# A change to a kernel

A Trainium2 kernel in raw Bass. Each change is traced through the code before it is run; then its result is given, and at the end why.

## The inputs

From the reference program:

~~~python
kernel_name = 'mk_gps_d1_gnn_r8_8e0326'
~~~

The reference program's inputs, by name, type and shape:

~~~text
x: float32 [384, 1024]
src: int32 [6528]
dst: int32 [6528]
edge_type_5: int32 [6528]
L0_gnn_edge_type_weights: float32 [4]
L0_gnn_wq: float32 [1024, 1024]
L0_gnn_bq: float32 [1024]
L0_gnn_wk: float32 [1024, 1024]
L0_gnn_bk: float32 [1024]
L0_gnn_wv: float32 [1024, 1024]
L0_gnn_bv: float32 [1024]
L0_gnn_wiq: float32 [1024, 1024]
L0_gnn_biq: float32 [1024]
L0_gnn_wik: float32 [1024, 1024]
L0_gnn_bik: float32 [1024]
L0_gnn_wiv: float32 [1024, 1024]
L0_gnn_biv: float32 [1024]
L0_gnn_wo: float32 [1024, 1024]
L0_gnn_bo: float32 [1024]
L0_mix_Wqkv: float32 [1024, 3072]
L0_mix_W1: float32 [64, 64]
L0_mix_b1: float32 [64]
L0_mix_W2: float32 [64, 1]
L0_mix_b2: float32 [1]
L0_mix_Wout: float32 [1024, 1024]
L0_mix_bout: float32 [1024]
L0_ffn_q_node_w: float32 [15, 1024]
L0_ffn_q_node_b: float32 [15]
L0_ffn_q_w1: float32 [16, 1024, 64]
L0_ffn_q_b1: float32 [16, 64]
L0_ffn_q_w2: float32 [16, 64, 1024]
L0_ffn_q_b2: float32 [16, 1024]
L0_ffn_k_node_w: float32 [15, 1024]
L0_ffn_k_node_b: float32 [15]
L0_ffn_k_w1: float32 [16, 1024, 64]
L0_ffn_k_b1: float32 [16, 64]
L0_ffn_k_w2: float32 [16, 64, 1024]
L0_ffn_k_b2: float32 [16, 1024]
L0_ffn_v_node_w: float32 [15, 1024]
L0_ffn_v_node_b: float32 [15]
L0_ffn_v_w1: float32 [16, 1024, 64]
L0_ffn_v_b1: float32 [16, 64]
L0_ffn_v_w2: float32 [16, 64, 1024]
L0_ffn_v_b2: float32 [16, 1024]
~~~

## The kernel

This version passes the check below. Parts that the changes do not touch are left out, as marked.

~~~python
from contextlib import ExitStack
import concourse.bass as bass
from concourse import mybir
F32 = mybir.dt.float32
F32R = mybir.dt.float32r
BF16 = mybir.dt.bfloat16
I32 = mybir.dt.int32
ALU = mybir.AluOpType
ACT = mybir.ActivationFunctionType
AX_X = mybir.AxisListType.X
P = 128
N = 384
D = 1024
NT = N // P
KT = D // P
MB = 256
GROUPS = D // MB
DH = 64
HG = MB // DH
# ... lines 20 to 26 left out
C_BQKV, C_BIQ, C_BIK, C_BIV, C_B1, C_MB1, C_MB2, C_ETW, C_NB = 0, 24, 32, 40, 48, 72, 73, 74, 78
C_ZERO = C_NB + 48
PP = C_ZERO + 2
U_GNN = 6 * GROUPS
U_OUT = U_GNN + 3 * GROUPS
# ... lines 32 to 44 left out
class Index:
    def __init__(self, base, it=None, step=0):
        self.base, self.it, self.step = base, it, step
    def __add__(self, k):
        return Index(self.base + k, self.it, self.step)
    def value(self, times=1, plus=0):
        fixed = self.base * times + plus
        return fixed if self.it is None else self.it * (self.step * times) + fixed
    def slot(self, k):
        assert self.step % k == 0
        return self.base % k
    def turn(self, k):
        assert self.step % k == 0
        return Index(self.base // k, self.it, self.step // k)
# ... lines 59 to 62 left out
        self.base, self.it, self.per = self.n, it, per
# ... lines 64 to 70 left out
def fill_of(n):
    late = n.base >= U_FFN
    return Index(2 * n.base + PRE + (LN_FILLS - 2 * GROUPS if late else 0), n.it, 2 * n.step)
# ... lines 74 to 77 left out
def t_gnn(g, h, t):
    return Index(T_GNN0 + 12 * g.base + 3 * h + t, g.it, 12 * g.step)
# ... lines 80 to 86 left out
def pv_gnn(g, h):
    return Index(PV_GNN0 + 4 * g.base + h, g.it, 4 * g.step)
PV_NODE = PV_GNN0 + 4 * GROUPS
PV_SEL = PV_NODE + 2
def s_of(kind, g, h, t):
    return Index((0 if kind == "mix" else 12 * GROUPS) + 12 * g.base + 3 * h + t, g.it, 12 * g.step)
# ... lines 93 to 99 left out
def program(nc, x, wstream, ecols, pp_in, table, w1m, w2m, bo, bout, nodes, b2, out):
    with ExitStack() as ctx:
# ... lines 102 to 118 left out
        T_X, T_Q, T_K, T_V = 0, KT, 2 * KT, 3 * KT
# ... lines 120 to 187 left out
        g_full = sem("g_full")
        g_hi = sem("g_hi")
        g_free = sem("g_free")
        s_full = sem("s_full")
        e_in = sem("e_in")
        e_done = sem("e_done")
# ... lines 194 to 196 left out
        o_full = sem("o_full")
# ... lines 198 to 235 left out
        def _(pool):
# ... lines 237 to 282 left out
            def split_lo(n):
                pool.wait_ge(w_hi_ready, n + 1)
                nc.gpsimd.tensor_tensor(flat(w_lo[n % 2][:, :, :]), raw[:, n % 2, :], flat(w_hi[n % 2][:, :, :]),
                                        ALU.subtract).then_inc(w_lo_pool, 1)
            def split_mix(c):
                both = slice(2 * c, 2 * c + 2)
                own.done(nc.gpsimd.tensor_copy(oTm_hi[:, both, :], o_acc[:, both, :]))
                nc.gpsimd.tensor_tensor(oTm_lo[:, both, :], o_acc[:, both, :], oTm_hi[:, both, :],
                                        ALU.subtract).then_inc(split_done, 1)
            def split_gnn(gi):
                pool.wait_ge(o_free, pv_gnn(Index(gi), HG - 1).value(1, 2))
# ... lines 294 to 305 left out
            split_lo(U_GNN + 4)
            split_mix(2)
            split_mix(3)
            for n in (U_GNN + 5, U_GNN + 7, U_GNN + 8, U_GNN + 10, U_GNN + 11):
                split_lo(n)
# ... lines 311 to 317 left out
            split_lo(U_OUT + 1)
            split_gnn(1)
            split_gnn(2)
            pool.wait_ge(g_full, fill_of(Index(U_OUT)).value())
            pool.dma_start(node_raw[:, :, :], nodes).then_inc(node_in, 16)
            pool.dma_start(b2_raw01[:, :, :], b2[:, 0:2, :]).then_inc(b2_in, 16)
            pool.wait_ge(o_free, pv_gnn(Index(GROUPS - 1), HG - 1).value(1, 2))
            pool.dma_start(b2_raw2[:, :], b2[:, 2, :]).then_inc(b2_in, 16)
            split_gnn(3)
            pool.wait_ge(e_done, 3 + S_FFN0)
            own.done(nc.gpsimd.memset(neg_leaf[:, :], -BIG))
            own.done(nc.gpsimd.affine_select(out=neg_leaf[:, :], in_=neg_leaf[:, :], compare_op=ALU.is_ge, fill=0.0,
                                             base=0, pattern=[[1, D]], channel_multiplier=-DH))
            nc.gpsimd.affine_select(out=neg_leaf[:, :], in_=neg_leaf[:, :], compare_op=ALU.is_ge, fill=0.0,
                                    base=DH - 1, pattern=[[-1, D]], channel_multiplier=DH).then_inc(leaf_ready, 1)
            nc.gpsimd.memset(nsel[:, :], 0.0).then_inc(leaf_ready, 1)
        @block.scalar
        def _(act):
# ... lines 336 to 338 left out
            def split_hi(n):
                s = n.slot(2)
                act.wait_ge(raw_in[s], n.turn(2).value(16, 16))
                if n.it is None and U_OUT + 6 <= n.base <= U_FFN:
                    act.wait_ge(wo_full, WO_END[n.base - U_OUT - 6])
                elif not (n.it is None and n.base < 2):
                    act.wait_ge(g_full, fill_of(n + -1).value())
                nc.scalar.activation(flat(w_hi[s][:, :, :]), raw[:, s, :], ACT.Copy).then_inc(w_hi_ready, 1)
            def take_T(n, hi, tile, bias, func=ACT.Identity, tiles=(0, 1)):
                for m in tiles:
# ... lines 349 to 358 left out
            def take_K(n, m, col):
                act.wait_ge(g_full, (fill_of(n) + m).value(1, 1))
                for a, r in enumerate((low, high)):
                    if col is None:
                        ins = nc.scalar.activation(k_st[r, m, a, :], g_bank[m][r, 0:N], ACT.Copy)
                    else:
                        ins = nc.scalar.activation(k_st[r, m, a, :], g_bank[m][r, 0:N], ACT.Identity,
                                                   bias=pp[r, col + m:col + m + 1])
                ins.then_inc(g_hi, 1)
            def take_Q(n, m, col):
                act.wait_ge(g_full, (fill_of(n) + m).value(1, 1))
                for to_own in (True, False):
                    for a, r in enumerate((low, high)):
                        to = r if to_own else (high, low)[a]
                        if col is None:
                            ins = nc.scalar.activation(q_st[to, m, a, :], g_bank[m][r, 0:N], ACT.Copy)
                        else:
                            ins = nc.scalar.activation(q_st[to, m, a, :], g_bank[m][r, 0:N], ACT.Identity,
                                                       bias=pp[r, col + m:col + m + 1])
                ins.then_inc(g_hi, 1)
            def take_V(n, half):
                act.wait_ge(g_full, (fill_of(n) + half).value(1, 1))
                t0, nt = (0, 2) if half == 0 else (2, 1)
                nc.scalar.activation(v_hi[:, t0:t0 + nt],
                                     g_bank[half][:, 0:nt * MB].rearrange("p (t h d) -> p t h d", h=HG, d=DH),
# ... lines 384 to 390 left out
            def take_norm(fill0, t):
                for j in range(2):
                    act.wait_ge(g_full, fill0 + 2 * t + j + 1)
                    nc.scalar.activation(act_hi[:, 4 * j:4 * j + 4, t * P:(t + 1) * P],
# ... lines 395 to 402 left out
            def exps(kind, g, h, tiles=range(NT)):
                for t in tiles:
                    q = s_of(kind, g, h, t)
                    s = q.slot(PR)
                    act.wait_ge(e_in, q.value(1, 1))
                    tile = p_ring[:, s, :]
                    if kind == "gnn":
                        ins = nc.scalar.activation(tile, tile, ACT.Exp, bias=nbias[:, s:s + 1], scale=-1.0,
                                                   accum_out=esum[:, s:s + 1])
                    else:
                        c = HG * t + h
                        ins = nc.scalar.activation(tile, s_bank[q.slot(3)][:, 0:N], ACT.Exp, bias=nbias[:, s:s + 1],
                                                   scale=alpha[:, c:c + 1], accum_out=esum[:, s:s + 1])
                    ins.then_inc(e_done, 1)
            def take_pT(tile_of, tiles=range(NT)):
                for t in tiles:
                    f = tile_of(t)
                    act.wait_ge(t_full, f.value(1, 1))
                    nc.scalar.activation(pT_hi[:, :, t * P:(t + 1) * P],
                                         t_bank[f.slot(2)][:, 0:N].rearrange("p (m n) -> p m n", n=P),
                                         ACT.Copy).then_inc(t_hi, 1)
            def take_o(g, h, o):
                act.wait_ge(o_full, o.value(1, 1))
                to, far = ((low, high), (high, low))[h % 2]
                nc.scalar.activation(o_acc[to, 2 * g.base + h // 2, :], o_bank[far, 0:N], ACT.Copy).then_inc(o_half, 1)
# ... lines 428 to 432 left out
            def tanh_row(g):
                act.wait_ge(t_full, t_mix(g, 0).value(1, 1))
                nc.scalar.activation(row_e[:, :], t_bank[0][0:HG, 0:N], ACT.Tanh, bias=halfb2[0:HG, :],
                                     scale=0.5).then_inc(t_hi, 1)
            def exp_row(g):
                act.wait_ge(row_v, g.value(2, 1))
                nc.scalar.activation(row_e[:, :], row_e[:, :], ACT.Exp, bias=rowneg[0:HG, :], scale=0.5,
                                     accum_out=rowsum[0:HG, :]).then_inc(row_a_sem, 1)
            def take_alpha(g):
                act.wait_ge(t_full, t_mix(g, 1).value(1, 1))
                nc.scalar.activation(alpha, t_bank[1][:, 0:NT * HG], ACT.Copy).then_inc(t_hi, 1)
                act.wait_ge(t_hi, t_mix(g, 1).value(1, 1))
            def take_chain(u, m):
                take_T(Index(chain_unit(u)), act_hi, Index(T_Q + 2 * u), Index(C_BQKV + 2 * u), tiles=(m,))
            split_hi(Index(U_K0))
# ... lines 448 to 455 left out
            split_hi(Index(U_A0))
# ... lines 457 to 460 left out
            for m in range(2):
                take_K(Index(U_K0), m, None)
            act.wait_ge(half_ready, 1)
            hidden(Index(0), 0)
            split_hi(Index(U_Q0))
# ... lines 466 to 470 left out
            split_hi(Index(mix_v(0)))
            take_Q(Index(U_Q0), 0, None)
            take_alpha(Index(0))
            take_Q(Index(U_Q0), 1, None)
            def head_step(g, h, n, take):
                def tile(t):
                    return t_mix(g, 2 + 3 * h + t)
                take_pT(tile, (0, 1))
                if h < HG - 1:
                    exps("mix", g, h + 1, (0,))
                take_pT(tile, (2,))
                split_hi(n + 1)
                if h < HG - 1:
                    exps("mix", g, h + 1, (1, 2))
                take(0)
                take_o(g, h, pv_mix(g, h))
            for gi in range(GROUPS):
                g = Index(gi)
                n = Index(mix_v(gi))
                more = gi < GROUPS - 1
                u = 1 + 3 * gi
                split_hi(n + 1)
                if gi:
                    exps("mix", g, 0)
                    take_V(n, 0)
                else:
                    take_V(n, 0)
                    exps("mix", g, 0)
                take_V(n, 1)
                for h in range(HG):
                    def take(m):
                        if more and h == 2:
                            take_K(n + 3, m, None)
                        elif more:
# ... lines 505 to 507 left out
                        elif h == 2:
                            take_K(n + 3, m, C_BIK)
                        else:
                            take_Q(n + 4, m, C_BIQ)
                    if (gi, h) == (2, 1):
                        act.wait_ge(table_set, 16)
                    head_step(g, h, n + (1 + h), take)
                    if more and h == HG - 1:
                        hidden(g + 1, 0)
                    take(1)
                if more:
                    hidden(g + 1, 1)
                    split_hi(n + 6)
                    tanh_row(g + 1)
                    take_Q(n + 5, 0, None)
# ... lines 523 to 558 stand in the diff
            nc.scalar.activation(flat(node_hi[:, :, :]), flat(node_raw[:, :, :]), ACT.Copy).then_inc(node_hi_ready, 1)
            split_hi(Index(U_OUT + 5))
            split_hi(Index(U_OUT + 6))
            split_hi(Index(U_OUT + 7))
            late = fill_of(Index(U_FFN)).value() - LN_FILLS
            norm(x1, 1, 0)
            norm(x1, 1, 1)
            take_norm(late, 0)
            split_hi(Index(U_FFN))
# ... lines 568 to 572 left out
            def first_linear(f, n, tile):
                split_hi(n + 1)
# ... lines 575 to 579 left out
            for f in range(3):
# ... lines 581 to 585 left out
                if f < 2:
                    with act.Fori(0, 2) as it:
                        for s in range(2):
                            n = Index(U_FFN + 8 * f + 4 + s, it, 2)
                            second_bias(f, n, bass.ds(Index(MB * s, it, 2 * MB).value(), MB))
                            split_hi(n + 1)
                            take_T(n, qf_hi if f == 0 else kf_hi, Index(2 * s, it, 4), None)
            for u in range(GROUPS):
# ... lines 594 to 596 left out
                if u < GROUPS - 1:
                    split_hi(n + 1)
                for half in range(2):
                    take_N(n, half, vf_hi, cols)
            for t in range(NT):
                q = S_FFN0 + t
                act.wait_ge(e_in, q + 1)
                nc.scalar.activation(pf_ring[:, t, :], s_bank[q % 3][:, 0:N], ACT.Exp, bias=nbias[:, t:t + 1],
                                     scale=FFN_SCALE, accum_out=esum[:, t:t + 1]).then_inc(e_done, 1)
# ... lines 606 to 611 left out
        def _(dve):
            own = Steps(dve, dve_step)
            V = nc.vector
            for c, (s, k) in enumerate(((g_free, 2), (e_done, 3), (t_free, 2), (o_free, 1))):
                V.memset(small[:, 153 + c:154 + c], 0.0).then_inc(s, k)
            def split_lo(n):
                s = n.slot(2)
                dve.wait_ge(w_hi_ready, n.value(1, 1))
                V.tensor_tensor(flat(w_lo[s][:, :, :]), raw[:, s, :], flat(w_hi[s][:, :, :]), ALU.subtract) \
                 .then_inc(w_lo_ready, 1)
            low, high = slice(0, DH), slice(DH, P)
            def g_hi_wait(f):
                late = f.base >= fill_of(Index(U_OUT)).value()
                dve.wait_ge(g_hi, (f + (-2 * GROUPS if late else 0)).value(1, 1))
            def take_T(n, hi, lo, tile, bias, tiles=(0, 1)):
                for m in tiles:
# ... lines 628 to 643 left out
            def take_V(n, half):
                g_hi_wait(fill_of(n) + half)
                t0, nt = (0, 2) if half == 0 else (2, 1)
                V.tensor_tensor(v_lo[:, t0:t0 + nt],
                                g_bank[half][:, 0:nt * MB].rearrange("p (t h d) -> p t h d", h=HG, d=DH),
                                v_hi[:, t0:t0 + nt], ALU.subtract).then_inc(g_free, 1)
            def take_K(n, m, col):
                g_hi_wait(fill_of(n) + m)
                for a, (r, other) in enumerate(((low, high), (high, low))):
                    if col is None:
                        ins = V.tensor_tensor(k_st[other, m, a, :], g_bank[m][r, 0:N], k_st[r, m, a, :], ALU.subtract)
                    else:
                        ins = V.scalar_tensor_tensor(k_st[other, m, a, :], g_bank[m][r, 0:N],
                                                     pp[r, col + m:col + m + 1], k_st[r, m, a, :],
                                                     ALU.add, ALU.subtract)
                ins.then_inc(g_free, 1)
            def take_Q(n, m, col):
                g_hi_wait(fill_of(n) + m)
                for a, r in enumerate((low, high)):
                    if col is None:
                        ins = V.tensor_tensor(q_lo[r, m, a, :], g_bank[m][r, 0:N], q_st[r, m, a, :], ALU.subtract)
                    else:
                        ins = V.scalar_tensor_tensor(q_lo[r, m, a, :], g_bank[m][r, 0:N], pp[r, col + m:col + m + 1],
                                                     q_st[r, m, a, :], ALU.add, ALU.subtract)
                ins.then_inc(g_free, 1)
            def join(g, h, o):
                dve.wait_ge(o_half, o_turn(o))
                r = (low, high)[h % 2]
                k = 2 * g.base + h // 2
                V.tensor_tensor(o_acc[r, k, :], o_bank[r, 0:N], o_acc[r, k, :], ALU.add).then_inc(o_free, 1)
# ... lines 674 to 687 left out
            def take_norm(fill0, t):
                for j in range(2):
                    g_hi_wait(Index(fill0 + 2 * t + j))
                    at = act_lo[:, 4 * j:4 * j + 4, t * P:(t + 1) * P]
                    V.tensor_tensor(at, g_bank[j][:, :].rearrange("p (k n) -> p k n", n=P),
                                    act_hi[:, 4 * j:4 * j + 4, t * P:(t + 1) * P], ALU.subtract).then_inc(g_free, 1)
            def normalise(ring, q, slot):
                dve.wait_ge(e_done, q.value(1, 4))
# ... lines 696 to 698 left out
            def maxima(kind, g, h, tiles=range(NT)):
                for t in tiles:
                    q = s_of(kind, g, h, t)
                    s = q.slot(PR)
                    dve.wait_ge(s_full, q.value(1, 1))
                    src = s_bank[q.slot(3)][:, 0:N]
                    if kind == "gnn":
                        V.memset(esum[:, s:s + 1], 0.0)
                        V.tensor_tensor_reduce(out=p_ring[:, s, :], in0=src, in1=mask8[:, t, :], scale=-ATT_SCALE,
                                               scalar=TTR_START, op0=ALU.add, op1=ALU.min,
                                               accum_out=nbias[:, s:s + 1]).then_inc(e_in, 1)
                    else:
                        c = HG * t + h
                        own.done(V.reduce_max(nbias[:, s:s + 1], src, AX_X))
                        V.tensor_tensor(nbias[:, s:s + 1], nbias[:, s:s + 1], nalpha[:, c:c + 1], ALU.mult) \
                         .then_inc(e_in, 1)
            def normals(kind, g, h, tiles=range(NT)):
                for t in tiles:
                    q = s_of(kind, g, h, t)
                    normalise(p_ring, q, q.slot(PR))
            def take_pT(tile_of, tiles=range(NT)):
                for t in tiles:
                    f = tile_of(t)
                    dve.wait_ge(t_hi, f.value(1, 1))
                    cols = slice(t * P, (t + 1) * P)
                    V.tensor_tensor(pT_lo[:, :, cols], t_bank[f.slot(2)][:, 0:N].rearrange("p (m n) -> p m n", n=P),
                                    pT_hi[:, :, cols], ALU.subtract).then_inc(t_free, 1)
# ... lines 726 to 735 left out
            def row_max(g):
                dve.wait_ge(t_hi, t_mix(g, 0).value(1, 1))
                V.reduce_max(rowneg[0:HG, :], row_e[:, :], AX_X).then_inc(t_free, 1)
                dve.wait_ge(t_free, t_mix(g, 0).value(1, 3))
                V.tensor_scalar(rowneg[0:HG, :], rowneg[0:HG, :], -0.5, None, ALU.mult).then_inc(row_v, 1)
            def row_third(g):
                dve.wait_ge(row_a_sem, g.value(1, 1))
                own.done(V.reciprocal(rowinv[0:HG, :], rowsum[0:HG, :]))
                V.tensor_scalar(row_e[:, :], row_e[:, :], rowinv[0:HG, :], ATT_SCALE, ALU.mult, ALU.mult) \
                 .then_inc(row_v, 1)
            def take_alpha(g):
                dve.wait_ge(t_hi, t_mix(g, 1).value(1, 1))
                V.tensor_scalar(nalpha, t_bank[1][:, 0:NT * HG], -1.0, None, ALU.mult).then_inc(t_free, 1)
                dve.wait_ge(t_free, t_mix(g, 1).value(1, 3))
            def take_chain(u, m):
                take_T(Index(chain_unit(u)), act_hi, act_lo, Index(T_Q + 2 * u), Index(C_BQKV + 2 * u), tiles=(m,))
            def add_bias(t):
                own.done(V.tensor_tensor(y_acc[:, t, :], y_acc[:, t, :], bo_b[:, :], ALU.add))
            def add_out(n, half):
                cols = slice((n.base - U_OUT) * MB, (n.base - U_OUT + 1) * MB)
                dve.wait_ge(g_full, (fill_of(n) + half).value(1, 1))
                t0, nt = (0, 2) if half == 0 else (2, 1)
                at = y_acc[:, t0:t0 + nt, cols]
                V.tensor_tensor(at, at, g_bank[half][:, 0:nt * MB].rearrange("p (t m) -> p t m", m=MB),
                                ALU.add).then_inc(g_free, 1)
# ... lines 761 to 765 left out
            split_lo(Index(U_K0))
# ... lines 767 to 769 left out
            V.tensor_scalar(halfb2[0:HG, :], pp[0:HG, C_MB2:C_MB2 + 1], 0.5, None, ALU.mult).then_inc(half_ready, 1)
# ... lines 771 to 776 left out
            split_lo(Index(U_A0))
# ... lines 778 to 788 left out
            take_K(Index(U_K0), 0, None)
            key_tile(3)
            take_K(Index(U_K0), 1, None)
            split_lo(Index(U_Q0))
# ... lines 793 to 798 left out
            split_lo(Index(mix_v(0)))
# ... lines 800 to 802 left out
            take_Q(Index(U_Q0), 0, None)
            take_alpha(Index(0))
            key_tile(9)
            take_Q(Index(U_Q0), 1, None)
            for c in range(10, KEY_TILES):
                key_tile(c)
            for gi in range(GROUPS):
                g = Index(gi)
                n = Index(mix_v(gi))
                more = gi < GROUPS - 1
                u = 1 + 3 * gi
                if gi == 0:
                    split_lo(n + 1)
                    take_V(n, 0)
                    maxima("mix", g, 0)
                    take_V(n, 1)
                    normals("mix", g, 0)
                else:
                    maxima("mix", g, 0)
                    split_lo(n + 1)
                    normals("mix", g, 0)
                    take_V(n, 0)
                    take_V(n, 1)
                for h in range(HG):
                    def take(m):
                        if more and h == 2:
                            take_K(n + 3, m, None)
                        elif more:
# ... lines 831 to 833 left out
                        elif h == 2:
                            take_K(n + 3, m, C_BIK)
                        else:
                            take_Q(n + 4, m, C_BIQ)
                    def tile(t):
                        return t_mix(g, 2 + 3 * h + t)
                    if (gi, h) == (3, 0):
                        dve.wait_ge(edge_out, 16 * ET)
                    take_pT(tile, (0, 1))
                    if h < HG - 1:
                        maxima("mix", g, h + 1, (0, 1))
                    take_pT(tile, (2,))
                    if h < HG - 1:
                        maxima("mix", g, h + 1, (2,))
                        normals("mix", g, h + 1, (0,))
                    split_lo(n + (2 + h))
                    take(0)
                    if h < HG - 1:
                        normals("mix", g, h + 1, (1, 2))
                    join(g, h, pv_mix(g, h))
                    take(1)
                if more:
                    row_max(g + 1)
                    split_lo(n + 6)
                    take_Q(n + 5, 0, None)
                    row_third(g + 1)
# ... lines 860 to 908 stand in the diff
                own.done(V.tensor_tensor(x1[:, t, cols], y_acc[:, t, cols], wo_bank[c][t][:, :], ALU.add))
            split_lo(Index(U_OUT + 3))
            own.done(V.tensor_tensor(bo_b[:, :], bo_b[:, :], bout_b[:, :], ALU.add))
            add_out(Index(U_OUT + 2), 0)
            split_lo(Index(U_OUT + 4))
            add_out(Index(U_OUT + 2), 1)
            add_out(Index(U_OUT + 3), 0)
            split_lo(Index(U_OUT + 5))
            add_out(Index(U_OUT + 3), 1)
            dve.wait_ge(g_free, fill_of(Index(U_OUT + 4)).value(1, 2))
# ... lines 919 to 923 left out
            split_lo(Index(U_OUT + 6))
# ... lines 925 to 929 left out
            split_lo(Index(U_OUT + 7))
# ... lines 931 to 940 left out
            split_lo(Index(U_FFN))
# ... lines 942 to 961 left out
            def first_linear(f, n, tile):
                split_lo(n + 1)
# ... lines 964 to 977 left out
            for f in range(3):
# ... lines 979 to 986 left out
                if f < 2:
                    with dve.Fori(0, 2) as it:
                        for s in range(2):
# ... lines 990 to 992 left out
                            split_lo(n + 1)
                            out_hi, out_lo = ((qf_hi, qf_lo), (kf_hi, kf_lo))[f]
                            take_T(n, out_hi, out_lo, Index(2 * s, it, 4), None)
            for u in range(GROUPS):
# ... lines 997 to 999 left out
                if u < GROUPS - 1:
                    split_lo(n + 1)
                for half in range(2):
                    take_N(n, half, vf_hi, vf_lo, cols)
            for t in range(NT):
                q = S_FFN0 + t
                dve.wait_ge(s_full, q + 1)
                own.done(V.reduce_max(nbias[:, t:t + 1], s_bank[q % 3][:, 0:N], AX_X))
                V.tensor_scalar(nbias[:, t:t + 1], nbias[:, t:t + 1], -FFN_SCALE, None, ALU.mult).then_inc(e_in, 1)
# ... lines 1009 to 1021 left out
        def _(pe):
# ... lines 1023 to 1028 left out
            def unit_ready(n):
                if n.it is None and n.base in ON_POOL:
                    pe.wait_ge(w_lo_pool, lo_turn(n.base) + 1)
                else:
                    pe.wait_ge(w_lo_ready, n.value(1, lo_turn(n.base) + 1 - n.base))
            def taken(f):
                pe.wait_ge(g_free, f.value(1, 2))
            def gemm_T(n, src_hi, src_lo, k0=0, tiles=(0, 1), after=None, halfway=None, at_start=None,
                       at_end=None, between=None):
                s = n.slot(2)
                for m in tiles:
# ... lines 1040 to 1044 left out
                    for k in range(KT):
# ... lines 1046 to 1056 left out
                        if halfway and k == (KT // 2 - 1 if not at_start else KT - 1):
                            halfway()
                        if between:
                            between(m, k)
# ... lines 1061 to 1063 left out
            def gemm_N(n, src_hi, src_lo, k0, half, after=None, halfway=None, at_end=None, between=None):
# ... lines 1065 to 1068 left out
                for t in ((0, 1), (2,))[half]:
                    out = g_bank[half][:, (t % 2) * MB:(t % 2) * MB + MB]
                    c = slice(t * P, (t + 1) * P)
                    for k in range(KT):
# ... lines 1073 to 1079 left out
                        if halfway and (k, t) == ((KT - 1, 0), (KT // 2 - 1, 2))[half]:
                            halfway()
                        if between:
                            between(t, k)
# ... lines 1084 to 1087 left out
                pe.wait_ge(ln_a, NT * n + t + 1)
                for j in range(2):
                    pe.wait_ge(g_free, fill0 + 2 * t + j + 1)
                    for k in range(4 * j, 4 * j + 4):
                        last = nc.tensor.transpose(g_bank[j][:, k % 4 * P:(k % 4 + 1) * P], nat[:, t, k * P:(k + 1) * P],
                                                   ident[:, :])
                    last.then_inc(g_full, 1)
            def head_scores(kind, g, h):
# ... lines 1096 to 1102 stand in the diff
                    mm(out, q_lo[:, m, a, c], k_st[:, m, a, :], start=False, stop=True).then_inc(s_full, 1)
            def head_T(kind, g, h, tile_of, tiles):
                for t in tiles:
                    q, f = s_of(kind, g, h, t), tile_of(t)
                    pe.wait_ge(p_ready, q.value(1, 1))
                    pe.wait_ge(t_free, f.value(1, 1))
                    for m in range(NT):
                        last = nc.tensor.transpose(t_bank[f.slot(2)][:, m * P:(m + 1) * P],
                                                   p_ring[:, q.slot(PR), m * P:(m + 1) * P], ident[:, :])
                    last.then_inc(t_full, 1)
            def head_out(h, last_tile, o):
                pe.wait_ge(t_free, last_tile.value(1, 3))
                pe.wait_ge(o_free, o.value(1, 1))
                todo = [(m, p) for m in range(NT) for p in (pT_hi, pT_lo)]
                for c, (m, p) in enumerate(todo):
                    last = mm(o_bank[:, 0:N], v_st[:, m, h, :, :].rearrange("p a d -> p (a d)"), p[:, m, :],
                              start=c == 0, stop=c == len(todo) - 1)
                last.then_inc(o_full, 1)
            def key_tiles(c):
                if c == 0:
                    pe.wait_ge(key_ready, 1)
                if c >= 3:
                    pe.wait_ge(key_free, c - 2)
                for j in range(min(4, ET - 4 * c)):
                    e = 4 * c + j
# ... lines 1128 to 1146 stand in the diff
                for c, (w, a) in enumerate(todo):
                    last = mm(o_bank[:, 0:N], w[:, (DH, 0)[a]:(DH, 0)[a] + P], k_st[:, m, a, :],
                              start=c == 0, stop=c == len(todo) - 1)
                last.then_inc(o_full, 1)
            def score_row(g):
                pe.wait_ge(o_free, pv_hid(g, 1).value(1, 2))
                pe.wait_ge(t_free, t_mix(g, 0).value(1, 1))
                for m in range(2):
                    last = mm(t_bank[0][0:HG, 0:N], w2bd[:, m, :], hid[:, m, :], start=m == 0, stop=m == 1)
                last.then_inc(t_full, 1)
            def weights_T(g):
                pe.wait_ge(row_v, g.value(2, 2))
                pe.wait_ge(t_free, t_mix(g, 1).value(1, 1))
                for t in range(NT):
                    last = mm(t_bank[1][:, t * HG:(t + 1) * HG], row_e[:, t * P:(t + 1) * P], ident[0:HG, 0:HG],
# ... lines 1162 to 1166 left out
            taken(fill_of(Index(U_K0)))
            first = Index(0)
            def in_K(m, k):
                if (m, k) in ((0, 6), (1, 2), (1, 6)):
                    key_tiles(((0, 6), (1, 2), (1, 6)).index((m, k)))
            def in_A(m, k):
                if (m, k) in ((0, 2), (0, 7), (1, 4)):
                    key_tiles(3 + ((0, 2), (0, 7), (1, 4)).index((m, k)))
                if (m, k) == (0, 4):
                    pe.wait_ge(w1_ready, 2)
                    taken(fill_of(Index(U_K0)))
                    hidden_layer(first, 0)
                if (m, k) == (1, 1):
                    taken(fill_of(Index(U_K0)) + 1)
# ... lines 1181 to 1183 left out
            def in_Q(m, k):
                if (m, k) in ((0, 2), (0, 7), (1, 4)):
                    key_tiles(6 + ((0, 2), (0, 7), (1, 4)).index((m, k)))
                if (m, k) == (1, 2):
                    weights_T(first)
# ... lines 1189 to 1191 left out
            gemm_T(Index(U_K0), act_hi, act_lo, T_X, between=in_K)
            gemm_T(Index(U_A0), act_hi, act_lo, T_X, between=in_A)
            gemm_T(Index(U_Q0), act_hi, act_lo, T_X, between=in_Q)
            for gi in range(GROUPS):
                g = Index(gi)
                n = Index(mix_v(gi))
                more = gi < GROUPS - 1
                source = [T_X] * 4 if more else [T_X, T_X, T_K, T_Q]
                if gi:
                    taken(fill_of(n + -1) + 1)
                    head_scores("mix", g, 0)
                    gemm_N(n, act_hi, act_lo, T_X, 0)
                else:
                    taken(fill_of(Index(U_Q0)) + 1)
                    gemm_N(n, act_hi, act_lo, T_X, 0, between=in_V)
                    pe.wait_ge(key_free, KEY_TILES)
                    head_scores("mix", g, 0)
                gemm_N(n, act_hi, act_lo, T_X, 1)
                for h in range(HG):
                    def tile(t):
                        return t_mix(g, 2 + 3 * h + t)
                    def first_half(m, k):
                        if k == 1 and h < HG - 1:
                            head_scores("mix", g, h + 1)
                        if k == 3:
                            head_T("mix", g, h, tile, (2,))
# ... lines 1218 to 1223 stand in the diff
                    if (gi, h) == (3, 3):
                        taken(fill_of(Index(chain_unit(3))) + 1)
                    head_T("mix", g, h, tile, (0, 1))
                    gemm_T(unit, act_hi, act_lo, source[h], tiles=(0,), between=first_half)
                    if h == 0:
                        taken(fill_of(n) + 1)
                    head_out(h, tile(2), pv_mix(g, h))
                    gemm_T(unit, act_hi, act_lo, source[h], tiles=(1,), between=second_half)
                if more:
                    def row_half(m, k):
                        if (m, k) == (0, 1):
                            taken(fill_of(n + 3) + 1)
                            hidden_layer(g + 1, 1)
                        if (m, k) == (0, 4):
                            score_row(g + 1)
                        if (m, k) == (1, 6):
# ... lines 1240 to 1265 stand in the diff
            def node_scores(c, end):
                for k in range(KT):
                    for a, b in ((node_hi, act_hi), (node_hi, act_lo), (node_lo, act_hi)):
                        last = mm(s_bank[0][0:48, c], a[:, k, :], b[:, k, c], start=k == 0 and b is act_hi and a is node_hi,
                                  stop=k == KT - 1 and a is node_lo)
                if end:
                    last.then_inc(o_full, 1)
            def wo_tile(c, kh, t, between=None):
                n = Index(U_OUT + GROUPS + 2 * c + kh)
# ... lines 1275 to 1280 left out
                for k in range(4):
# ... lines 1282 to 1286 left out
                    if between:
                        between(k)
# ... lines 1289 to 1304 left out
            wo_tile(1, 1, 2, between=first_norm).then_inc(wo_full, 1)
# ... lines 1306 to 1313 left out
            for f in range(3):
# ... lines 1315 to 1327 left out
                for u in range(GROUPS):
# ... lines 1329 to 1334 left out
                    if u:
                        gemm_T(n, act_hi, act_lo, after=leaf_mask)
                    else:
                        gemm_T(n, act_hi, act_lo, tiles=(0,), halfway=leaf_tiles, after=leaf_mask,
                               at_start=node_tiles if f == 0 else None)
                        gemm_T(n, act_hi, act_lo, tiles=(1,), after=leaf_mask)
                first = Index(U_FFN + 8 * f + 4)
                with pe.Fori(0, 2) as it:
                    for s in range(2):
                        n = first + s
                        n = Index(n.base, it, 2)
# ... lines 1346 to 1358 left out
                        if f < 2:
                            gemm_T(n, h_hi, h_lo, after=bias_T, at_end=lambda: taken(fill_of(n)))
                        else:
                            for half in range(2):
                                gemm_N(n, h_hi, h_lo, 0, half, after=bias_N, at_end=lambda: taken(fill_of(n)))
            end = fill_of(Index(UNITS))
            for t in range(NT):
                q = S_FFN0 + t
                c = slice(t * P, (t + 1) * P)
                pe.wait_ge(e_done, q + 1)
                product(s_bank[q % 3][:, 0:N], [((qf_hi[:, k, c], qf_lo[:, k, c]), (kf_hi[:, k, :], kf_lo[:, k, :]))
                                                for k in range(KT)]).then_inc(s_full, 1)
# ... lines 1371 to 1377 left out
            taken(end)
# ... lines 1379 to 1388 left out
def kernel(**inputs):
# ... lines 1390 to 1398 left out
    def rows(w):
        return np.ascontiguousarray(w.reshape(-1, P).T)
    def grouped(k, q, v):
        return [m[g] for g in range(GROUPS) for m in (k, q, v)]
    gnn = {k: arr("L0_gnn_" + k) for k in ("wq", "wk", "wv", "wiq", "wik", "wiv", "wo")}
    t = {k: units(w.T) for k, w in gnn.items()}
# ... lines 1405 to 1408 left out
    mix = {0: mk[0], U_Q0: mq[0]}
    for g in range(GROUPS):
        mix[mix_v(g)] = mv_[g]
        if g < GROUPS - 1:
            mix[mix_v(g) + 3], mix[mix_v(g) + 5] = mk[g + 1], mq[g + 1]
    for u, w in enumerate(list(t["wq"]) + list(t["wk"]) + list(t["wv"])):
        mix[chain_unit(u)] = w
    stream = [mix[n] for n in range(U_GNN)]
    stream += grouped(t["wik"], t["wiq"], t["wiv"])
    stream += list(units(arr("L0_mix_Wout"))) + list(halves(gnn["wo"].T))
# ... lines 1419 to 1436 left out
    ecols = np.stack([arr(n).reshape(ET, P).T for n in ("src", "dst", "edge_type_5")], axis=1)
# ... lines 1438 to 1451 left out
    for name, a in arrays.items():
        arrays[name] = a = np.ascontiguousarray(a)
        args[name] = nc.dram_tensor(f"{name}_dram", a.shape, mybir.dt.from_np(a.dtype), kind="ExternalInput").ap()
    args["table"] = nc.dram_tensor("edge_table", (N * N, 1), F32).ap()
    args["out"] = nc.dram_tensor("out_dram", (N, D), F32, kind="ExternalOutput").ap()
# ... lines 1457 to 1459 left out
~~~

## The check

Each version is built for the chip and then run in the instruction-level simulator with its race detector on. The run must end, and the outputs must be finite and agree with the reference within bounds. A version can fail by a data race, a semaphore race, a deadlock, NaN or inf, wrong values, a read of memory that it has not written, or a refusal by the build. The simulator fills memory that was never written with NaN and refuses most reads of bytes that still belong to an earlier tile.

## Change 1, to the kernel above

~~~diff
--- before.py
+++ after.py
@@ -523,36 +523,48 @@
                     exp_row(g + 1)
                     take_alpha(g + 1)
                     take_Q(n + 5, 1, None)
-            for gi in range(GROUPS):
-                g = Index(gi)
+            exps("gnn", Index(0), 0)
+            for gi in range(GROUPS + 1):
+                g, last = Index(gi), Index(gi - 1)
                 n = Index(U_GNN + 3 * gi + 2)
-                more = gi < GROUPS - 1
-                exps("gnn", g, 0)
+                def tile(h):
+                    return lambda t: t_gnn(g, h, t)
+                def last_tile(t):
+                    return t_gnn(last, HG - 1, t)
+                if gi:
+                    take_pT(last_tile, (0, 1))
+                    if gi < GROUPS:
+                        take_Q(n + -1, 1, C_BIQ + 2 * gi)
+                    take_pT(last_tile, (2,))
+                if gi == GROUPS:
+                    take_o(last, HG - 1, pv_gnn(last, HG - 1))
+                    break
                 split_hi(n + 1)
+                if gi:
+                    exps("gnn", g, 0)
+                    take_o(last, HG - 1, pv_gnn(last, HG - 1))
+                exps("gnn", g, 1)
                 take_V(n, 0)
-                exps("gnn", g, 1)
+                take_pT(tile(0))
                 take_V(n, 1)
+                split_hi(n + 2)
                 act.wait_ge(split_done, gi + 1)
-                take_pT(lambda t: t_gnn(g, 0, t))
+                take_o(g, 0, pv_gnn(g, 0))
+                take_pT(tile(1), (0, 1))
+                if gi < GROUPS - 1:
+                    take_K(n + 1, 0, C_BIK + 2 * (gi + 1))
+                take_pT(tile(1), (2,))
                 exps("gnn", g, 2)
-                split_hi(n + 2)
-                take_o(g, 0, pv_gnn(g, 0))
-                take_pT(lambda t: t_gnn(g, 1, t))
+                take_o(g, 1, pv_gnn(g, 1))
+                if gi < GROUPS - 1:
+                    take_K(n + 1, 1, C_BIK + 2 * (gi + 1))
+                split_hi(n + 3)
+                take_pT(tile(2), (0, 1))
                 exps("gnn", g, 3)
-                if more:
-                    act.wait_ge(s_full, s_of("gnn", g, 3, 2).value(1, 1))
-                    for m in range(2):
-                        take_K(n + 1, m, C_BIK + 2 * (gi + 1))
-                take_o(g, 1, pv_gnn(g, 1))
-                take_pT(lambda t: t_gnn(g, 2, t))
-                split_hi(n + 3)
-                if more:
+                take_pT(tile(2), (2,))
+                take_o(g, 2, pv_gnn(g, 2))
+                if gi < GROUPS - 1:
                     take_Q(n + 2, 0, C_BIQ + 2 * (gi + 1))
-                take_o(g, 2, pv_gnn(g, 2))
-                take_pT(lambda t: t_gnn(g, 3, t))
-                if more:
-                    take_Q(n + 2, 1, C_BIQ + 2 * (gi + 1))
-                take_o(g, 3, pv_gnn(g, 3))
             split_hi(Index(U_OUT + 3))
             split_hi(Index(U_OUT + 4))
             act.wait_ge(node_in, 16)
@@ -860,49 +872,60 @@
                     take_alpha(g + 1)
                     take_Q(n + 5, 1, None)
             dve.wait_ge(table_in, 16)
-            for gi in range(GROUPS):
-                g = Index(gi)
+            maxima("gnn", Index(0), 0)
+            normals("gnn", Index(0), 0)
+            for gi in range(GROUPS + 1):
+                g, last = Index(gi), Index(gi - 1)
                 n = Index(U_GNN + 3 * gi + 2)
                 more = gi < GROUPS - 1
-                maxima("gnn", g, 0)
+                def tile(h):
+                    return lambda t: t_gnn(g, h, t)
+                def last_tile(t):
+                    return t_gnn(last, HG - 1, t)
                 if gi:
-                    join(Index(gi - 1), HG - 1, pv_gnn(Index(gi - 1), HG - 1))
-                normals("gnn", g, 0)
+                    take_pT(last_tile, (0, 1))
+                    if gi < GROUPS:
+                        take_Q(n + -1, 1, C_BIQ + 2 * gi)
+                        maxima("gnn", g, 0)
+                    take_pT(last_tile, (2,))
+                if gi == GROUPS:
+                    join(last, HG - 1, pv_gnn(last, HG - 1))
+                    break
                 split_lo(n + 1)
+                if gi:
+                    normals("gnn", g, 0)
+                    join(last, HG - 1, pv_gnn(last, HG - 1))
+                maxima("gnn", g, 1)
                 take_V(n, 0)
-                maxima("gnn", g, 1)
+                take_pT(tile(0))
+                normals("gnn", g, 1)
                 take_V(n, 1)
-                normals("gnn", g, 1)
-                take_pT(lambda t: t_gnn(g, 0, t))
+                join(g, 0, pv_gnn(g, 0))
+                take_pT(tile(1), (0, 1))
                 maxima("gnn", g, 2)
-                normals("gnn", g, 2)
-                join(g, 0, pv_gnn(g, 0))
-                if not more:
+                if more:
+                    take_K(n + 1, 0, C_BIK + 2 * (gi + 1))
+                else:
                     dve.wait_ge(resid_in, 16 * (NT + 2))
                     add_out(n + 1, 0)
-                take_pT(lambda t: t_gnn(g, 1, t))
+                take_pT(tile(1), (2,))
+                normals("gnn", g, 2)
+                join(g, 1, pv_gnn(g, 1))
                 maxima("gnn", g, 3)
                 if more:
-                    for m in range(2):
-                        take_K(n + 1, m, C_BIK + 2 * (gi + 1))
+                    take_K(n + 1, 1, C_BIK + 2 * (gi + 1))
+                else:
+                    add_out(n + 1, 1)
+                take_pT(tile(2), (0, 1))
                 normals("gnn", g, 3)
-                if not more:
-                    add_out(n + 1, 1)
-                join(g, 1, pv_gnn(g, 1))
-                take_pT(lambda t: t_gnn(g, 2, t))
-                if not more:
-                    split_lo(n + 3)
+                take_pT(tile(2), (2,))
+                join(g, 2, pv_gnn(g, 2))
                 if more:
                     take_Q(n + 2, 0, C_BIQ + 2 * (gi + 1))
                 else:
+                    split_lo(n + 3)
                     add_out(n + 2, 0)
-                join(g, 2, pv_gnn(g, 2))
-                take_pT(lambda t: t_gnn(g, 3, t))
-                if more:
-                    take_Q(n + 2, 1, C_BIQ + 2 * (gi + 1))
-                else:
                     add_out(n + 2, 1)
-            join(Index(GROUPS - 1), HG - 1, pv_gnn(Index(GROUPS - 1), HG - 1))
             def add_wo(c, t):
                 dve.wait_ge(wo_full, ((2, 3, 4), (5, 6, 8))[c][t])
                 cols = slice(c * 512, (c + 1) * 512)
@@ -1096,7 +1119,10 @@
                 m, a = h // 2, h % 2
                 for t in range(NT):
                     q = s_of(kind, g, h, t)
-                    pe.wait_ge(e_done, q.value(1, 1))
+                    if kind == "mix" or (g.base, h) == (0, 0):
+                        pe.wait_ge(e_done, q.value(1, 1))
+                    else:
+                        pe.wait_ge(e_in, q.value(1, -2))
                     c = slice(t * P, (t + 1) * P)
                     out = s_bank[q.slot(3)][:, 0:N]
                     mm(out, q_st[:, m, a, c], k_st[:, m, a, :], start=True, stop=False)
@@ -1128,19 +1154,6 @@
                     last = nc.tensor.transpose(s_bank[c % 3][:, j * P:(j + 1) * P],
                                                ekey[:, e:e + 1].to_broadcast([P, P]), ident[:, :])
                 last.then_inc(key_full, 1)
-            def rest_of_group(kind, g, n, t_of, o_of, fill_tile):
-                for h in range(HG):
-                    def transposes(*tiles):
-                        head_T(kind, g, h, lambda t: t_of(h, t), tiles)
-                    def halfway():
-                        transposes(2)
-                        if h < 2:
-                            head_scores(kind, g, h + 2)
-                    transposes(0, 1)
-                    fill_tile(h, halfway)
-                    if h == 0:
-                        taken(fill_of(n + 1))
-                    head_out(h, t_of(h, 2), o_of(h))
             def hidden_layer(g, m):
                 pe.wait_ge(o_free, pv_hid(g, m).value(1, 1))
                 todo = [(w, a) for a in range(2) for w in (w1_hi, w1_lo)]
@@ -1218,6 +1231,9 @@
                     def second_half(m, k):
                         if k == 5 and more and h == HG - 1:
                             hidden_layer(g + 1, 0)
+                        if k == 6 and not more and h == HG - 1:
+                            taken(fill_of(unit) + 1)
+                            head_scores("gnn", Index(0), 0)
                     unit = n + (1 + h)
                     if (gi, h) == (3, 2):
                         taken(fill_of(Index(chain_unit(7))) + 1)
@@ -1240,26 +1256,98 @@
                             weights_T(g + 1)
                     gemm_T(n + 5, act_hi, act_lo, T_X, between=row_half)
             for gi in range(GROUPS):
-                g = Index(gi)
+                g, last = Index(gi), Index(gi - 1)
                 n = Index(U_GNN + 3 * gi + 2)
-                def next_tile(i, halfway):
-                    if gi < GROUPS - 1:
-                        gemm_T(n + (1 + i // 2), act_hi, act_lo, (T_K, T_Q)[i // 2], tiles=(i % 2,), halfway=halfway)
-                    else:
-                        gemm_N(n + (1 + i // 2), oTm_hi, oTm_lo, 0, i % 2, halfway=halfway)
-                taken(fill_of(n + -1) + 1)
-                head_scores("gnn", g, 0)
-                if gi == 0:
+                more = gi < GROUPS - 1
+                def T(h, *tiles):
+                    head_T("gnn", g, h, lambda t: t_gnn(g, h, t), tiles)
+                def last_T(*tiles):
+                    head_T("gnn", last, HG - 1, lambda t: t_gnn(last, HG - 1, t), tiles)
+                def out(h):
+                    head_out(h, t_gnn(g, h, 2), pv_gnn(g, h))
+                def in_V0(t, k):
+                    if gi and (t, k) == (0, 7):
+                        last_T(2)
+                    if (t, k) == (1, 1):
+                        head_scores("gnn", g, 1)
+                    if gi and (t, k) == (1, 5):
+                        head_out(HG - 1, t_gnn(last, HG - 1, 2), pv_gnn(last, HG - 1))
+                def in_V1(t, k):
+                    if k == 3:
+                        T(0, 2)
+                if gi:
+                    last_T(0, 1)
+                else:
                     taken(fill_of(Index(chain_unit(11))) + 1)
-                gemm_N(n, act_hi, act_lo, T_V, 0)
-                head_scores("gnn", g, 1)
-                gemm_N(n, act_hi, act_lo, T_V, 1)
-                if gi == GROUPS - 1:
+                gemm_N(n, act_hi, act_lo, T_V, 0, between=in_V0)
+                T(0, 0, 1)
+                gemm_N(n, act_hi, act_lo, T_V, 1, between=in_V1)
+                def first_out():
+                    taken(fill_of(n) + 1)
+                    out(0)
+                if more:
+                    def in_K(m, k):
+                        if (m, k) == (0, 2):
+                            first_out()
+                        if (m, k) == (0, 4):
+                            T(1, 0, 1)
+                        if (m, k) == (0, 6):
+                            head_scores("gnn", g, 2)
+                        if (m, k) == (1, 0):
+                            T(1, 2)
+                        if (m, k) == (1, 4):
+                            out(1)
+                        if (m, k) == (1, 6):
+                            head_scores("gnn", g, 3)
+                    def in_Q(m, k):
+                        if (m, k) == (0, 0):
+                            T(2, 0, 1)
+                        if (m, k) == (0, 3):
+                            T(2, 2)
+                        if (m, k) == (0, 7):
+                            out(2)
+                        if (m, k) == (1, 6):
+                            taken(fill_of(n + 2) + 1)
+                            head_scores("gnn", g + 1, 0)
+                    gemm_T(n + 1, act_hi, act_lo, T_K, between=in_K)
+                    gemm_T(n + 2, act_hi, act_lo, T_Q, between=in_Q)
+                else:
+                    def in_W0(t, k):
+                        if (t, k) == (0, 3):
+                            first_out()
+                        if (t, k) == (0, 6):
+                            T(1, 0, 1)
+                        if (t, k) == (1, 1):
+                            head_scores("gnn", g, 2)
+                        if (t, k) == (1, 4):
+                            T(1, 2)
+                        if (t, k) == (2, 1):
+                            out(1)
+                        if (t, k) == (2, 6):
+                            head_scores("gnn", g, 3)
+                    def in_W1(t, k):
+                        if (t, k) == (0, 2):
+                            T(2, 0, 1)
+                        if (t, k) == (0, 6):
+                            T(2, 2)
+                        if (t, k) == (1, 2):
+                            out(2)
                     pe.wait_ge(split_done, GROUPS)
-                rest_of_group("gnn", g, n, lambda h, t: t_gnn(g, h, t), lambda h: pv_gnn(g, h), next_tile)
+                    for half in range(2):
+                        gemm_N(n + 1, oTm_hi, oTm_lo, 0, half, between=in_W0)
+                    for half in range(2):
+                        gemm_N(n + 2, oTm_hi, oTm_lo, 0, half, between=in_W1)
+            def in_W2(t, k):
+                last = Index(GROUPS - 1)
+                if (t, k) == (0, 0):
+                    head_T("gnn", last, HG - 1, lambda t: t_gnn(last, HG - 1, t), (0, 1))
+                if (t, k) == (0, 5):
+                    head_T("gnn", last, HG - 1, lambda t: t_gnn(last, HG - 1, t), (2,))
+                if (t, k) == (1, 2):
+                    head_out(HG - 1, t_gnn(last, HG - 1, 2), pv_gnn(last, HG - 1))
             for u in (2, 3):
                 for half in range(2):
-                    gemm_N(Index(U_OUT + u), oTm_hi, oTm_lo, 0, half)
+                    gemm_N(Index(U_OUT + u), oTm_hi, oTm_lo, 0, half, between=in_W2 if u == 2 else None)
             pe.wait_ge(split_done, 2 * GROUPS)
             pe.wait_ge(e_done, 3 + S_FFN0)
             ln_fill = fill_of(Index(U_FFN)).value() - LN_FILLS
~~~

### Trace

1. The diff in order.
 - ACT loop: runs to GROUPS + 1. Head 3 of a group moves into the next trip, `split_hi`, `take_K` and `take_Q` move, and the `s_full` wait before `take_K` goes.
 - DVE loop: the same shape. `take_V(n, 1)` now stands after `take_pT(tile(0))` and `normals("gnn", g, 1)`.
 - `head_scores`: gnn heads other than (0, 0) wait on `e_in` at q-2 instead of `e_done` at q+1 (s_bank ring of 3).
 - `rest_of_group` is removed, and with it `taken(fill_of(n + 1))` before head 0's output.
 - `second_half`: issues the gnn (0, 0) scores at k 6 of the last mix unit.
 - PE gnn loop: `between` callbacks. `first_out` has `taken(fill_of(n) + 1)`. `in_W2` holds the last head.

2. Is an s_bank overwritten too early? For gnn the bank is read only by the DVE `tensor_tensor_reduce(... in0=src ...).then_inc(e_in, 1)`. The exponential works on `p_ring`. Tile q reuses the bank of q-3, whose reduction brings e_in to q-2. With 48 mix tiles, head (0, 1) starts at q=51 and waits for 49, so tile 48 is done. Head (3, 3) ends at q=95 and waits for 93. The (0, 0) scores at q=48..50 follow mix readers on ACT, and they keep `e_done` at q+1 with its initial 3, so tile q-3 is done. The ring closes.

3. Does the early score of the next group find its operands? Trip 0 issues `head_scores("gnn", g + 1, 0)` at Q (1, 6), behind `taken(fill_of(n + 2) + 1)`. What `taken` proves must be counted. `g_free` starts at 2 and gains one per consumed fill, so consuming fills 0..x gives x+3. `taken(f)` waits for f+2, which proves fills through f-1. With f+1 as argument it proves f, the Q m=0 half. Head 0 uses m=0 only, so this is exactly enough, and it does not wait for the half still being computed. The mix call in `second_half` closes by the same count.

4. Are `k_st` and `q_st` overwritten while scores read them? K m=0 is taken after its fill, and scores 0 and 1 stand earlier on PE. K m=1 is taken after (1, 7), with scores 2 at (0, 6) and scores 3 at (1, 6). Q m=0 follows scores 1, and Q m=1 follows scores 3. The Trainium skill states that matmuls start and complete in program order, and each take on ACT waits on `g_full`, each on DVE on `g_hi`, which ACT raises after that wait. The removed `s_full` wait is therefore replaced by position.

5. Can `p_ring`, `esum` or `nbias` be reused early? PR is left out, but the old order held two heads alive. Now `maxima(g, 0)` follows the previous head 2's `take_pT`, `maxima(g, 2)` follows all of head 0, and `maxima(g, 3)` follows all of head 1. The `normals` two heads back, which waits on `e_done`, always comes first. At most two heads are alive.

6. Can `pT` be overwritten under `head_out`? ACT runs `take_o` for the previous head, and DVE `join`, before the next head's first `take_pT`. Both rest on `o_full`. The last head of a group has its `take_o` and `join` before `take_pT(tile(0))`. Closed.

7. Is there a cycle? In a middle trip, Q (1, 6) needs DVE `take_Q(n + 2, 0)`, which stands after `join(g, 2)`, and `out(2)` was issued at (0, 7). V half 1 needs Q m=1 taken. DVE does that after `last_T(0, 1)`, which PE issues before V. In the last group, `out(1)` at W0 half 1 (2, 1) needs `take_pT(tile(1), (2,))` behind `add_out(n + 1, 0)`, whose fill is complete by then. `in_W2` needs `normals("gnn", g, 3)`, already possible. No cycle appears in the printed lines.

8. Who protects V? The old head's last output is issued in V0 (1, 5), before V0's `g_full` at the end of t=1, so overwriting tiles 0 and 1 is safe. Tile 2 of V is written later still. The write-after-read side closes.

9. Does head 0's output see the new V, tile 2 included? `head_out` multiplies `v_st[:, m, h, :, :]` for m in 0, 1, 2. Tile 2 comes from half 1: `take_V(n, 1)` on ACT writes `v_hi[:, 2:3]`, DVE writes `v_lo[:, 2:3]`, then `g_free` rises. The declarations are left out, but these are the only printed V producers for that product. Let f = fill_of(n). Half 0 is fill f and half 1 is fill f+1. After DVE takes half 1, `g_free` is f+4. The removed code had `taken(fill_of(n + 1))`, which is (f+2)+2 = f+4, exactly that. The new `first_out` has `taken(fill_of(n) + 1)`, which is f+3: only half 0 is proved.

10. Does another wait cover the gap? The mix loop uses the same f+3, but there DVE runs `take_V(n, 1)` before `take_pT`, so `head_out`'s `t_free` wait implies both halves. In the new gnn loop DVE runs `take_V(n, 0)`, `take_pT(tile(0))`, `normals("gnn", g, 1)`, `take_V(n, 1)`. The `t_free` wait of `head_out(0)` is met before half 1 is touched. ACT too runs `take_pT(tile(0))` first and `take_V(n, 1)` after. The `o_free` wait concerns the previous group's `join`, also earlier on DVE. K m=0 reuses bank 0, which needs fill f consumed, again f+3. `unit_ready(n + 1)` concerns `split_lo(n + 1)`, earlier still. In group 3, `split_done` is a Pool event on mix outputs.

11. The timing: PE finishes V half 1, issues K m=0 through k=2, then `out(0)` at (0, 2). Meanwhile ACT must copy tile 2 and DVE must finish `normals("gnn", g, 1)` and subtract. Nothing makes PE wait for either. The reads of V tile 2 are unordered with those writes in each of the four groups; `in_W0` at (0, 3) has the same shape. The stale bytes there are finite V from the mix or the preceding group, so neither NaN nor unwritten memory comes first.

12. The forecast ranks the missing order on V tile 2 first: PE reads against ACT and DVE writes, a race a detector should flag. Wrong values would be only its consequence. The score-bank, ring and deadlock questions close.

Verdict before the run: it fails with a data race (chance of passing: 7 in 100).

### Result

The version failed with a data race.

~~~text
RaceCondition: Single-core race (core 0)
WRITE(v_st) without proper synchronization with prior op READ(v_st) which is PE instruction #1915, but this WRITE is only synchronized with PE instructions through #1900.
Prior Instruction I-6397 :  PE Matmult out=[dt.float32@o_bank_set:[[512, 128], [1, 384]]] in=[dt.float32r@pT_lo_set+768:[[1152, 128], [1, 384]], dt.float32r@v_st_set+1024:[[1536, 128], [1, 128]]] start_tensor_calc=False stop_tensor_calc=True tile_size=(128, 128) tile_position=(0, 0)  update:S[o_full]++1
Current Instruction I-1090 : ACT Activation wait:S[g_full]>=60 out=[dt.float32r@v_st_set+1024:[[1536, 128], [128, 4], [1, 64]]] in=[dt.float32@g_bank1_set:[[512, 128], [1, 256]], 0, 1, 0] func=ActivationFunctionType.Copy  update:S[g_hi]++1
~~~

## Trying a fix

Steps 9 to 11 found this. The read of `v_st` at +1024 is tile 2, head 0, in `head_out`. The unsynchronised write is ACT's `take_V(n, 1)`, with `g_full` at 60. `first_out` must wait for f+4, as the removed line did; it serves every group.

~~~diff
--- before.py
+++ after.py
@@ -1284,5 +1284,5 @@
                 gemm_N(n, act_hi, act_lo, T_V, 1, between=in_V1)
                 def first_out():
-                    taken(fill_of(n) + 1)
+                    taken(fill_of(n + 1))
                     out(0)
                 if more:
~~~

At f+4, DVE has subtracted V half 1, which itself follows ACT's copy, so tile 2 is ordered in all four groups, through `in_K` and `in_W0` alike. The risk is a cycle. Before `take_V(n, 1)`, DVE and ACT need only head 0's transposes, head 1's scores and the previous head's output, all issued earlier on PE, and none needs `out(0)`. Rings and left-out overlays could still hide a second fault. Chance of passing: 85 in 100.

The patched version passed the check.

The pass confirms that waiting for half 1's DVE take orders tile 2 in every group; the patched version was not run on a chip. The patch cures the fault. It gives up overlap of `take_V(n, 1)` with the rest of K or W0. Moving `take_V(n, 1)` ahead of the whole `take_pT(tile(0))` would close a cycle: `in_V1` issues `T(0, 2)` at k 3, before half 1's `g_full`, and its `t_free` wait needs head 0's first tile taken. Between `take_pT(tile(0), (0, 1))` and `take_pT(tile(0), (2,))` on both engines it would order tile 2 without that cycle; this was not run. "need only" is false: `split_hi(n + 1)` also needs `raw_in`, and `take_V(n, 1)` half 1's `g_full`.

## Why change 1 failed

A wait on `g_free` proves only the fills inside its count, and an operand written in two halves needs the later one, by that count or by another wait that implies it, as `t_free` does in the mix loop. The rule comes from the code's counts. Before the change `taken(fill_of(n + 1))` in `rest_of_group` protected tile 2, and DVE's `take_V(n, 1)` ahead of `take_pT` did so too. The Trainium skill's architecture overview says that engines synchronise only through semaphores, so a chip could also multiply the previous V of tile 2.

The trace in hindsight. Steps 9 to 11 decided it, and they hold: the count falls one short of what tile 2 needs, and the DVE order lets `t_free` pass before `take_V(n, 1)`. Step 8 covers the reads by the old head. The write-after-read in the message is against the new head 0's read, which the simulator reached before ACT's copy; it is the missing order of steps 9 to 11 seen from the write. Step 5 rested on the left-out `PR`, and step 7 on partly hidden gemm bodies and waits. Step 9 rested on the hidden declarations, and the message confirms that ACT's V write lands in `v_st_set`. Step 10's bank 0 count also rested on hidden gemm lines. The patched version's pass supports the closures of the score banks, rings and deadlock in the simulator, and no second fault showed. Whether stale values would exceed the bounds was not run.

To carry over. When a step whose signal lets a consumer on another engine start (here `take_pT`) is moved ahead of a producer step on its own engine (here `take_V(n, 1)`), look again at every wait that had covered the producer only through that order, here `t_free`. If it no longer does, some other wait of the consumer must reach the producer's last increment, here `taken` counted against the last fill that writes the operand.
